# A change to a kernel

A Trainium2 kernel in raw Bass. Each change is traced through the code before it is run; then its result is given, and at the end why.

## The inputs

From the reference program:

~~~python
kernel_name = 'mk_prb_d1_jaxref_r8_0198f3'
~~~

The reference program's inputs, by name, type and shape:

~~~text
L0_attn_x: float32 [8, 512, 128]
L0_attn_Wq: float32 [128, 128]
L0_attn_bq: float32 [128]
L0_attn_Wk: float32 [128, 128]
L0_attn_bk: float32 [128]
L0_attn_Wv: float32 [128, 128]
L0_attn_bv: float32 [128]
L0_attn_Wo: float32 [128, 128]
L0_attn_bo: float32 [128]
L0_attn_attn_scale: float32 [1]
L0_ffn_Wr: float32 [128, 8]
L0_ffn_W1: float32 [8, 128, 512]
L0_ffn_b1: float32 [8, 512]
L0_ffn_W2: float32 [8, 512, 128]
L0_ffn_b2: float32 [8, 128]
L0_ffn_fw1: float32 [128, 512]
L0_ffn_fb1: float32 [512]
L0_ffn_fw2: float32 [512, 128]
L0_ffn_fb2: float32 [128]
~~~

## The kernel

This version passes the check below. Parts that the changes do not touch are left out, as marked.

~~~python
from contextlib import ExitStack
import concourse.bass as bass
from concourse import mybir
ALU = mybir.AluOpType
ACT = mybir.ActivationFunctionType
AX = mybir.AxisListType
F32 = mybir.dt.float32
BF16 = mybir.dt.bfloat16
I32 = mybir.dt.int32
P = 128
B, T = 8, 512
TOK = B * T
TPB = T // P
NT = TOK // P
H, D = 16, 8
G = 4
W = 32
CHUNK = 64
F = 512
FC = F // P
E, TOPK = 8, 2
CAP = max(int(1.25 * (1024 * TOPK / E)), 4)
# ... lines 23 to 27 left out
FAR = 1.0e6
# ... lines 29 to 34 left out
class Count:
    def __init__(self, sem, base=0):
        self.sem, self.base, self.n = sem, base, 0
    def inc(self, ins):
        self.n += 1
        ins.then_inc(self.sem, 1)
        return ins
    def wait(self, eng):
        eng.wait_ge(self.sem, self.base + self.n)
def moe_attention_kernel(nc, x, Wq, bq, Wk, bk, Wv, bv, Wo, bo, attn_scale,
# ... lines 45 to 47 left out
    xnT_d = nc.dram_tensor("xnT_d", (P, TOK), F32, kind="Internal").ap()
# ... lines 49 to 54 left out
    with ctx:
        def sb(name, shape, dt=F32, c=ctx):
            return c.enter_context(nc.sbuf_tensor(name, shape, dt))
        def banks(name, n, c, dt=F32):
            return c.enter_context(nc.psum_tensor(name, [P, n, 512], dt))
        def sem(name):
            return ctx.enter_context(nc.semaphore(name))
        s_pass = sem("waits_passed")
        x_all = sb("x_all", [P, NT, P])
        yfb_all = sb("yfb_all", [P, NT, P])
# ... lines 65 to 67 left out
        BC = [("b2", E * P), ("fb2", P), ("bv", P), ("bo", P)]
# ... lines 69 to 75 left out
        NBR = E * FC + FC + 2
        bT = sb("bT", [P, NBR])
        idx = sb("idx", [P, TOPK, NT], I32)
        wgt = sb("wgt", [P, TOPK + 1, NT])
        qT = sb("qT", [P, 2, H, T], BF16)
        kT = sb("kT", [P, 2, H, T], BF16)
        v_s = sb("v_s", [P, 2, TPB, H, W])
        g1 = sb("g1", [P, 2, TOPK, TPB, P])
# ... lines 84 to 102 stand in the diff
        rstd = sb("rstd", [P, NT], c=c1)
        mhalf = sb("mhalf", [P, NT], c=c1)
        qs = sb("qs", [P, 2, T], c=c1)
# ... lines 106 to 130 stand in the diff
        s_wl = sem("weights_loaded")
        s_rows = sem("rows_loaded")
        s_scl = sem("scale_loaded")
        s_bcr = sem("broadcast_rows_loaded")
        s_const = sem("consts_ready")
# ... lines 136 to 142 left out
        a_ld = [sem(f"qkx_loaded{i}") for i in range(2)]
# ... lines 144 to 161 left out
        s_xl = [sem(f"xnT_loaded{i}") for i in range(2)]
# ... lines 163 to 166 left out
        s_g = sem("gelu_done")
        s_y = sem("yfb_in_psum")
        s_yc = sem("yfb_copied")
        s_z = sem("shifted_logits")
        s_e = sem("exp_logits")
# ... lines 172 to 177 stand in the diff
        s_xtc = sem("xgT_ready")
        s_h2 = sem("expert_h_in_psum")
        s_g2 = sem("expert_gelu_done")
        s_y2 = sem("expert_y_in_psum")
        s_y2c = sem("expert_y_ready")
        s_yst = sem("expert_y_stores_done")
# ... lines 184 to 189 stand in the diff
                    r = 32 * a + D * c
                    sp.dma_start(qT[r:r + D, slot, :, :],
                                 qp_d[a].rearrange("(h d) t -> d h t", d=D)[:, :, bass.ds(nb * T, T)]).then_inc(sem, 16)
                    sp.dma_start(kT[r:r + D, slot, :, :],
                                 kp_d[c].rearrange("(h d) t -> d h t", d=D)[:, :, bass.ds(nb * T, T)]).then_inc(sem, 16)
# ... lines 195 to 202 stand in the diff
            def _(sp):
                sp.sem_inc(s_st[0], 1)
                sp.sem_inc(s_st[1], 1)
                sp.sem_inc(s_xst[0], 1)
                sp.sem_inc(s_xst[1], 1)
                for c in range(4):
                    t0 = c * NT // 4
                    sp.dma_start(x_all[:, t0:t0 + NT // 4, :],
                                 x_rows[t0 * P:(t0 + NT // 4) * P, :].rearrange("(n p) c -> p n c", p=P)).then_inc(s_x[c], 16)
                    if c == 0:
                        for n, w in enumerate((Wq, Wk, Wv, Wo)):
                            sp.dma_start(wn[:, n, :], w).then_inc(s_wn, 16)
                        sp.dma_start(brows[0:E * FC, :], b1.rearrange("e (c p) -> (e c) p", p=P)).then_inc(s_rows, 16)
                        sp.dma_start(brows[FB1C:FB1C + FC, :], fb1.rearrange("(c p) -> c p", p=P)).then_inc(s_rows, 16)
                        sp.dma_start(brows[BQC:BQC + 1, :], bq.rearrange("(a p) -> a p", a=1)).then_inc(s_rows, 16)
                        sp.dma_start(brows[BKC:BKC + 1, :], bk.rearrange("(a p) -> a p", a=1)).then_inc(s_rows, 16)
                        sp.dma_start(scale_s[:, :],
                                     attn_scale.rearrange("(a p) -> a p", a=1).to_broadcast([P, 1])).then_inc(s_scl, 16)
                        sp.dma_start(wr_s[:, :], Wr).then_inc(s_wl, 16)
                sp.dma_start(bc[:, 0:E * P],
                             b2.rearrange("(a e) p -> a (e p)", a=1).to_broadcast([P, E * P])).then_inc(s_bcr, 16)
                for name, v in (("fb2", fb2), ("bv", bv), ("bo", bo)):
                    sp.dma_start(bc[:, bc_at[name]:bc_at[name] + P],
                                 v.rearrange("(a p) -> a p", a=1).to_broadcast([P, P])).then_inc(s_bcr, 16)
                sp.dma_start(fw1_s[:, :], fw1).then_inc(b_w, 16)
# ... lines 228 to 240 left out
                for k in range(2):
                    sp.dma_start(kT[QROWS:SROWS, k, :, :].rearrange("p h (a t) -> p (h a) t", t=P),
                                 ones_bf[0:2, :].unsqueeze(1).to_broadcast([2, H * T // P, P])).then_inc(s_clq, 16)
                with sp.Fori(0, B // 2) as i:
                    for k in range(2):
# ... lines 246 to 248 left out
                        sp.dma_start(xnT_d[:, bass.ds(n * T, T)], xnT[:, k, :]).then_inc(s_xst[k], 16)
# ... lines 250 to 252 left out
                        sp.sem_inc(s_pass, 1)
                        for m, d in enumerate((qp_d, kp_d)):
                            sp.dma_start(d.rearrange("j p t -> p j t")[:, :, bass.ds(n * T, T)],
                                         parts[:, k, m, :, :]).then_inc(s_st[k], 16)
                for k in range(2):
# ... lines 258 to 269 stand in the diff
                ch = Count(s_c0)
                pool.sem_inc(s_xnc, 1)
                ch.inc(pool.memset(ident[:, :], 0.0))
                ch.inc(pool.memset(after_bf[:, :], 0.0))
                ch.inc(pool.memset(keep_min[:, :], HUGE))
                pool.memset(g1[:, :, :, :, :], 0.0).then_inc(s_zero, 1)
                pool.memset(ones_bf[:, :], 1.0).then_inc(s_const, 1)
                pool.memset(ones_nt[:, :], 1.0).then_inc(s_const, 1)
                ch.wait(pool)
                pool.affine_select(out=ident[:, :], in_=ident[:, :], compare_op=ALU.not_equal, fill=1.0,
                                   base=0, pattern=[[-1, P]], channel_multiplier=1).then_inc(s_const, 1)
                pool.affine_select(out=after_bf[:, :], in_=after_bf[:, :], compare_op=ALU.is_ge, fill=-1.0,
                                   base=0, pattern=[[1, P]], channel_multiplier=-1).then_inc(s_const, 1)
                for lo, base, step, channel, fill in ((CHUNK, -CHUNK, 0, 1, 0.0), (CHUNK, CHUNK, 1, -1, 0.0),
                                                      (0, 0, 1, -1, 0.0), (0, CHUNK - 1, 0, -1, HUGE)):
                    half = keep_min[:, lo:lo + CHUNK]
                    ch.inc(pool.affine_select(out=half, in_=half, compare_op=ALU.is_ge, fill=fill, base=base,
                                              pattern=[[step, CHUNK]], channel_multiplier=channel))
                    ch.wait(pool)
                for e in range(E):
                    ins = pool.memset(w8[:, e:e + 1], float(E - e))
                ins.then_inc(s_const, 1)
                ch.inc(pool.memset(mhalf[:, :], -0.5))
                ch.wait(pool)
# ... lines 294 to 297 left out
                def keep(i, k):
                    n = 2 * i + k
                    pool.wait_ge(s_xn, n + 1)
                    pool.tensor_copy(xn_all[:, bass.ds(n * TPB, TPB), :], xn_s[:, k, :, :]).then_inc(s_xnc, 1)
# ... lines 302 to 313 left out
                ch.wait(pool)
                pool.affine_select(out=ident_bf[:, :], in_=ident_bf[:, :], compare_op=ALU.not_equal, fill=1.0,
                                   base=0, pattern=[[-1, P]], channel_multiplier=1).then_inc(b_c, 1)
                for lo, base, step, channel, fill in ((0, 0, -1, 1, MASKED), (0, CHUNK - 1, 0, -1, MASKED),
# ... lines 318 to 321 left out
                    ch.wait(pool)
# ... lines 323 to 328 left out
            def _(dve):
# ... lines 330 to 333 left out
                def layer_norm(n, k, ch):
# ... lines 335 to 337 left out
                    for j in range(TPB):
                        ins = dve.tensor_scalar(xn_s[:, k, j, :],
# ... lines 340 to 345 left out
                    ch.wait(dve)
                    dve.sem_inc(s_xn, 1)
                def statistics(c):
                    tiles = range(c * NT // 4, (c + 1) * NT // 4)
                    dve.wait_ge(s_x[c], 16)
                    for t in tiles:
                        ins = dve.bn_stats(stats[:, t, :], x_all[:, t, :])
                    ins.then_inc(s_bs, 1)
                    dve.wait_ge(s_bs, 3 * c + 1)
                    for t in tiles:
                        ins = dve.bn_aggr(mv[:, t, :], stats[:, t, :])
                    ins.then_inc(s_bs, 1)
                    dve.wait_ge(s_bs, 3 * c + 2)
                    dve.tensor_scalar(vare[:, tiles[0]:tiles[-1] + 1], mv[:, tiles[0]:tiles[-1] + 1, 1], EPS, None,
                                      ALU.add).then_inc(s_bs, 1)
                def batch(i, k, ch, last=False):
                    n = 2 * i + k
                    for m, col in ((0, BQC), (1, BKC)):
                        dve.wait_ge(s_qk, 2 * n + m + 1)
                        if m == 0:
                            dve.tensor_scalar(qs[:, m, :], pq[:, m, :], bT[:, col:col + 1], scale_s[:, :],
                                              ALU.add, ALU.mult).then_inc(s_qs, 1)
                        else:
                            dve.tensor_scalar(qs[:, m, :], pq[:, m, :], bT[:, col:col + 1], None,
                                              ALU.add).then_inc(s_qs, 1)
# ... lines 371 to 378 left out
                    dve.tensor_copy(logits[:, bass.ds(n * TPB, TPB), :],
                                    pl[:, 0, 0:TPB * E].rearrange("p (j e) -> p j e", e=E)).then_inc(s_lc, 1)
# ... lines 381 to 386 left out
                def fallback_out(f):
                    dve.wait_ge(s_y, f + 1)
                    dve.tensor_tensor(yfb_all[:, bass.ds((2 * f + 1) * TPB, TPB), :],
                                      py[:, 0, :].rearrange("p (j c) -> p j c", c=P),
                                      bcast("fb2").unsqueeze(1).to_broadcast([P, TPB, P]), ALU.add).then_inc(s_yc, 1)
                PER = 2 * TPB
                ch = Count(s_dv)
# ... lines 394 to 396 left out
                assert ch.n == PER // 2
# ... lines 398 to 400 left out
                batch(0, 0, Count(s_dv, PER // 2))
# ... lines 402 to 404 left out
                with dve.Fori(0, B // 2 - 1) as i:
                    cl = Count(s_dv, PER + i * PER)
                    batch(i, 1, cl)
                    batch(i, 2, cl)
                    assert cl.n == PER
                batch(B // 2 - 1, 1, None, last=True)
# ... lines 411 to 481 stand in the diff
                act.activation(wT[:, :, :], pq[:, 0, :].rearrange("p (w c) -> p w c", c=P), ACT.Copy).then_inc(s_wtc, 1)
                act.wait_ge(s_wt, 2)
                act.activation(bT[:, :], pl[:, 0, 0:NBR], ACT.Copy).then_inc(s_wtc, 1)
                act.sem_inc(s_g, 1)
# ... lines 486 to 489 left out
                def gelus(i, k, chunks):
                    for c in chunks if k == 1 else ():
                        act.wait_ge(s_h, FC * i + c + 1)
                        act.activation(hfb[:, c, :], ph[:, c % 2, :], ACT.Gelu,
                                       bias=bT[:, FB1C + c:FB1C + c + 1]).then_inc(s_g, 1)
# ... lines 495 to 514 left out
                act.activation(pr[:, :, :], tmp[:, :, :], ACT.Exp).then_inc(s_e, 1)
            @block.tensor
            def _(pe):
# ... lines 518 to 524 left out
                pe.transpose(pl[:, 0, 0:NBR], brows[:, :], ident[0:NBR, 0:NBR]).then_inc(s_wt, 1)
                def fb_first(f, chunks):
                    for c in chunks:
                        if c >= 2:
                            pe.wait_ge(s_g, FC * f + c)
                        pe.matmul(ph[:, c % 2, :], fw1_s[:, c * P:(c + 1) * P], xnT[:, 1, :],
                                  start=True, stop=True).then_inc(s_h, 1)
                def fb_second(f, tiles):
                    if 0 in tiles:
                        pe.wait_ge(s_g, FC * f + FC + 1)
                        pe.wait_ge(s_yc, f + 1)
                    for t in tiles:
                        for c in range(FC):
                            mm = pe.matmul(py[:, 0, t * P:(t + 1) * P], hfb[:, c, t * P:(t + 1) * P],
                                           fw2_s[:, c, :], start=(c == 0), stop=(c == FC - 1))
                    if TPB - 1 in tiles:
                        mm.then_inc(s_y, 1)
# ... lines 542 to 546 left out
                def batch(i, k, last=False):
# ... lines 548 to 553 left out
                    for j in range(TPB):
                        mm = pe.matmul(pl[:, 0, j * E:(j + 1) * E], xnT[:, k % 2, j * P:(j + 1) * P], wr_s[:, :],
                                       start=True, stop=True)
                    mm.then_inc(s_lg, 1)
                    if k == 1:
                        fb_first(i, (0, 1))
                    elif k == 2:
                        fb_second(i, (0, 1))
                    if not last:
                        transpose_xn(n + 1, k + 1)
                    if k == 1:
                        fb_first(i, (2, 3))
                    elif k == 2:
                        fb_second(i, (2, 3))
                transpose_xn(0, 0)
                pe.wait_ge(s_wl, 16)
                pe.wait_ge(s_wtc, 2)
                batch(0, 0)
                pe.wait_ge(b_w, 32)
                with pe.Fori(0, B // 2 - 1) as i:
                    for k in (1, 2):
# ... lines 575 to 591 stand in the diff
        hT = sb("hT", [P, 2, FC, CAP], c=cm)
# ... lines 593 to 599 stand in the diff
        cp = sb("cp", [P, 2, 8, P], BF16, c=cm)
        half = sb("half", [P, 2, HS, 8, P // 2], BF16, c=cm)
        quarter = sb("quarter", [P, HS, 8, P // 4], BF16, c=cm)
        eighth = sb("eighth", [P, HS, 8, P // 8], BF16, c=cm)
        negm = sb("negm", [P, H, TPB], c=cm)
        shift = sb("shift", [P, 2, H, TPB], BF16, c=cm)
        shT = sb("shT", [P, 2, P], BF16, c=cm)
        pm = banks("pm", 6, cm)
# ... lines 608 to 613 stand in the diff
        b_m = sem("b_block_maxima")
        b_cp = sem("b_odd_slot_copied")
        b_h = sem("b_odd_slot_halved")
        b_q = sem("b_odd_maxima_steps")
        b_n = sem("b_negated_maxima")
        b_hi = sem("b_shift_high")
        b_sh = sem("b_shift_ready")
        b_t = sem("b_shift_in_psum")
        b_tc = sem("b_shiftT_ready")
        b_st = [sem(f"b_shift_stored{i}") for i in range(2)]
        def slot_pieces(s):
            out, at = [], 0
            for h in range(H):
                for qt in range(TPB):
                    done, n = 0, TPB - qt
                    while done < n:
                        g = at // 8
                        m = min(n - done, 4 - at % 4)
                        if g == s:
                            out.append((h, qt, qt + done, m, at % 8))
                        at += m
                        done += m
            return out
        with cm, nc.Block() as block:
            @block.sync
            def _(sp):
                def next_qk(p, k):
                    sp.wait_ge(b_s, p * NS + NS)
                    sp.sem_inc(s_pass, 1)
                    load_qk(sp, B - 2 - p + 2 * k, k, b_ld[k])
                HB = B // 4
                with sp.Fori(1, HB) as i:
                    for k in range(2):
# ... lines 647 to 653 stand in the diff
                        next_qk(B // 2 + 2 * i + k, k)
                        for j in range(2):
                            e = 2 * (2 * i + k) + j
                            sp.wait_ge(s_y2, e + 1)
                            sp.sem_inc(s_pass, 1)
                            sp.dma_start(w1_s[:, j, :], W1.rearrange("e d f -> (e d) f")[bass.ds(e * P, P), :]).then_inc(s_we[j], 16)
                            sp.dma_start(w2_s[:, j, :, :],
                                         W2.rearrange("e f d -> (e f) d")[bass.ds(e * F, F), :].rearrange("(c p) n -> p c n", p=P)).then_inc(s_we[j], 16)
                            sp.dma_start(xg_s[:, j, 0:2, :],
                                         xg_d[bass.ds(e * CAP, 2 * P), :].rearrange("(s p) c -> p s c", p=P)).then_inc(s_we[j], 16)
                            sp.dma_start(xg_s[0:CAP - 2 * P, j, 2, :],
                                         xg_d[bass.ds(e * CAP + 2 * P, CAP - 2 * P), :]).then_inc(s_we[j], 16)
                sp.wait_ge(b_st[1], 16 * (B // 2) + 1)
                load_shifts(sp, 0, 0)
            @block.gpsimd
            def _(pool):
                pool.sem_inc(s_yst, 2)
# ... lines 671 to 676 stand in the diff
                            out=xg_d[:, :], out_offset=bass.IndirectOffsetOnAxis(ap=idx[:, a, t:t + 1], axis=0),
                            in_=xn_all[:, t, :], in_offset=None,
                            bounds_check=SLOTS - 1, oob_is_err=False).then_inc(s_sc, 16)
                with pool.Fori(0, E // 2) as i:
                    for k in range(2):
                        e = 2 * i + k
                        pool.wait_ge(s_y2c, e + 2)
                        pool.dma_start(y_d[bass.ds(e * CAP, 2 * P), :].rearrange("(s p) c -> p s c", p=P),
                                       y_s[:, k, 0:2, :]).then_inc(s_ys[k], 16)
                        pool.dma_start(y_d[bass.ds(e * CAP + 2 * P, CAP - 2 * P), :],
                                       y_s[0:CAP - 2 * P, k, 2, :]).then_inc(s_ys[k], 16)
# ... lines 688 to 690 left out
            def _(dve):
# ... lines 692 to 696 left out
                def odd_maxima(n, k, h, step):
                    dve.wait_ge(b_q, 3 * (2 * n + h) + step + 4)
                    if step == 0:
# ... lines 700 to 705 left out
                    else:
                        odd = blkmax[:, k, :].rearrange("p (t o b) -> p t o b", o=2, b=8)[:, HS * h:HS * (h + 1), 1, :]
                        dve.tensor_reduce(odd, eighth[:, :, :, :], AX.X, ALU.max).then_inc(b_q, 1)
# ... lines 709 to 712 left out
                def row_maxima(n, k):
                    dve.wait_ge(b_q, 6 * n + 4)
                    dve.wait_ge(b_m, n * (NS // 2) + 2)
                    dve.wait_ge(b_sh, n + 1)
                    v, at = blkmax[:, 1 - k, :].rearrange("p (h b) -> p h b", h=H), 0
                    for qt in range(TPB):
                        ins = dve.tensor_reduce(negm[:, :, qt], v[:, :, at:at + TPB - qt], AX.X, ALU.max, negate=True)
                        at += TPB - qt
                        ins.then_inc(b_n, 1)
# ... lines 722 to 737 left out
                def maxima(n, k, extra):
                    for s in range(NS):
                        if s % 2 == 0:
                            dve.wait_ge(b_s, 2 * NS + n * NS + s + 1)
                            dve.tensor_reduce(blkmax[:, k, s * 8:s * 8 + 8],
                                              pm[:, slot_bank(s):slot_bank(s) + 2, :].rearrange("p a (b c) -> p (a b) c", c=P),
                                              AX.X, ALU.max).then_inc(b_m, 1)
                            if s >= 2:
                                halve(n, s // 2 - 1)
                            finish(n, k, s)
                        if s in (12, 14, 16):
                            odd_maxima(n, k, 0, (s - 12) // 2)
                        if s in extra:
                            extra[s]()
                def expert_out(e, j):
                    dve.wait_ge(s_y2, e + 3)
                    dve.wait_ge(s_yst, e + 1)
                    dve.tensor_tensor(y_s[:, j, 0:2, :], py[:, 0, 0:2 * P].rearrange("p (s c) -> p s c", c=P),
                                      bc[:, bass.ds(e * P, P)].unsqueeze(1).to_broadcast([P, 2, P]), ALU.add)
                    dve.tensor_tensor(y_s[0:CAP - 2 * P, j, 2, :], py[0:CAP - 2 * P, 0, 2 * P:3 * P],
                                      bc[0:CAP - 2 * P, bass.ds(e * P, P)], ALU.add).then_inc(s_y2c, 1)
                def fallback_out(n):
                    dve.wait_ge(s_y, B // 2 + n + 1)
# ... lines 761 to 767 stand in the diff
                with dve.Fori(0, B // 4) as i:
                    for k in range(2):
                        n = 2 * i + k
                        maxima(B // 2 + n, k, {9: lambda: expert_out(2 * n, 0),
                                               19: lambda: expert_out(2 * n + 1, 1)})
# ... lines 773 to 775 left out
            def _(act):
# ... lines 777 to 781 left out
                def shift_rows(n, k, i):
# ... lines 783 to 785 left out
                    act.dma_start(sh_d.rearrange("b r t -> (b r) t")[bass.ds((B + 1 - n - 2 * k) * P, P), :], shT[:, k, :]).then_inc(b_st[k], 16)
                def copy_odd(n, s):
                    act.wait_ge(b_s, 2 * NS + n * NS + s + 1)
# ... lines 789 to 791 left out
                def gelu(e, j, c):
                    act.wait_ge(s_h2, FC * e + c + 1)
                    act.activation(hT[:, j, c, :], ph[:, c % 2, 0:CAP], ACT.Gelu,
                                   bias=bT[:, bass.ds(B1C + e * FC + c, 1)]).then_inc(s_g2, 1)
                with act.Fori(0, B // 4) as i:
                    for k in range(2):
                        n = 2 * i + k
                        for s in range(1, NS, 2):
                            copy_odd(n, s)
                            if s in FB1:
                                c = FB1.index(s)
                                act.wait_ge(s_h, FC * (B // 2 + n) + c + 1)
                                act.activation(hf[:, c, :], ph[:, c % 2, :], ACT.Gelu,
                                               bias=bT[:, FB1C + c:FB1C + c + 1]).then_inc(s_g, 1)
# ... lines 806 to 827 left out
            def _(pe):
                pe.sem_inc(b_s, 2 * NS)
# ... lines 830 to 832 left out
                def scores(n, k, s):
                    pe.wait_ge(b_cp if s % 2 else b_m, n * (NS // 2) + s // 2 + 1)
# ... lines 835 to 841 left out
                    for h, qt, kt, m, at in slot_pieces(s):
                        bank, c0 = slot_bank(s) + at // 4, (at % 4) * P
# ... lines 844 to 852 left out
                def batch_maxima(n, k, i, between):
                    pe.wait_ge(b_ld[k], 16 * 18 * (i + 1))
                    for s in range(NS):
                        scores(n, k, s)
                        for piece in between.get(s, ()):
                            piece()
                        if s == TS:
                            transpose_shifts(n)
                def fb_first(n, k, i, c):
                    if c == 0:
                        pe.wait_ge(s_xl[k], 16 * i + 16)
                        pe.wait_ge(s_yc, B // 2 + n + 1)
                    elif c == 1:
# ... lines 866 to 872 stand in the diff
                        pe.wait_ge(s_g, FC * (B // 2 + n) + FC + h)
                    for c in range(FC // 2 * h, FC // 2 * (h + 1)):
                        mm = pe.matmul(py[:, 0, t * P:(t + 1) * P], hf[:, c, t * P:(t + 1) * P],
                                       fw2_s[:, c, :], start=(c == 0), stop=(c == FC - 1))
                    if t == TPB - 1 and h == 1:
                        mm.then_inc(s_y, 1)
                def ex_turn(e, j, n):
                    pe.wait_ge(s_we[j], 64 * n + 64)
                    pe.wait_ge(s_g2, FC * e + 1)
                    pe.wait_ge(b_tc, B // 2 + n + 1)
                    for s, (s0, rows) in enumerate(ST):
                        mm = pe.transpose(p_turn[:, s0:s0 + rows], xg_s[0:rows, j, s, :], ident[0:rows, 0:rows])
                    mm.then_inc(s_xt, 1)
                def ex_first(e, j, c):
# ... lines 887 to 890 left out
                    elif c >= 2:
                        pe.wait_ge(s_g2, FC * e + c)
                    pe.matmul(ph[:, c % 2, 0:CAP], w1_s[:, j, c * P:(c + 1) * P], xgT[:, j, :],
                              start=True, stop=True).then_inc(s_h2, 1)
                def ex_second(e, j, s, h):
                    if s == 0:
                        pe.wait_ge(s_g2, FC * e + FC + h)
                    s0, n = ST[s]
                    for c in range(FC // 2 * h, FC // 2 * (h + 1)):
                        mm = pe.matmul(py[0:n, 0, s * P:(s + 1) * P], hT[:, j, c, s0:s0 + n],
# ... lines 901 to 916 stand in the diff
                        between = {}
                        for j in range(2):
                            e, o = 2 * n + j, EX0[j]
                            between.setdefault(o, []).append(lambda e=e, j=j: ex_turn(e, j, n))
                            for c in range(FC):
                                between.setdefault(o + 1 + c, []).append(lambda e=e, j=j, c=c: ex_first(e, j, c))
                            for s in range(len(ST)):
                                for h in range(2):
                                    at = min(o + 5 + 2 * s + h, o + 9)
                                    between.setdefault(at, []).append(lambda e=e, j=j, s=s, h=h: ex_second(e, j, s, h))
                        between.setdefault(TS, []).append(lambda: pe.wait_ge(s_g2, FC * (2 * n + 2) + 1))
                        batch_maxima(B // 2 + n, k, i + B // 4, between)
                transpose_shifts(B)
        c12.close()
        c2 = ExitStack()
        pb = sb("pb", [P, RING, UNIT], c=c2)
        o_raw = sb("o_raw", [P, 2, T], c=c2)
        rd = sb("rd", [P, 2, TPB, G], c=c2)
        oq = sb("oq", [P, 2, TPB, H, D], c=c2)
        oT = sb("oT", [P, T], c=c2)
# ... lines 937 to 979 left out
        with c2, nc.Block() as block:
            @block.sync
            def _(sp):
                sp.wait_ge(b_st[0], 16 * (B // 2) + 17)
                load_shifts(sp, 1, 1)
                with sp.Fori(1, B // 2) as i:
                    for k in range(2):
# ... lines 987 to 993 left out
                        sp.dma_start(xT2[:, k, :], xnT_d[:, bass.ds(n * T, T)]).then_inc(a_ld[k], 16)
            @block.gpsimd
            def _(pool):
                pool.sem_inc(a_ost, 2)
                STEPS = 8
                def rest(i, k):
# ... lines 1000 to 1002 left out
                    def step(ins):
                        ch.inc(ins)
                        ch.wait(pool)
# ... lines 1006 to 1056 left out
            def _(dve):
# ... lines 1058 to 1061 left out
                def new_v(n, k):
                    dve.wait_ge(a_v, n + 3)
                    dve.tensor_tensor(v_s[:, k % 2, :, :, 0:D],
                                      pv[:, 0, :].rearrange("p (j h d) -> p j h d", h=H, d=D),
                                      bcast("bv").rearrange("p (h d) -> p h d", d=D).unsqueeze(1).to_broadcast([P, TPB, H, D]),
                                      ALU.add).then_inc(a_vc, 1)
# ... lines 1068 to 1084 left out
                def normalise(gg, k, g):
# ... lines 1086 to 1088 left out
                    dve.reciprocal(rd[:, g % 2, :, :], o4[:, :, :, D]).then_inc(a_rd, 1)
                    dve.wait_ge(a_rd, gg + 1)
                    for j in range(TPB):
                        ins = dve.tensor_tensor(oq[:, k % 2, j, g * G:(g + 1) * G, :], o4[:, j, :, 0:D],
                                                rd[:, g % 2, j, :].unsqueeze(2).to_broadcast([P, G, D]), ALU.mult)
                    ins.then_inc(a_oq, 1)
# ... lines 1095 to 1097 left out
                def result(n, k):
# ... lines 1099 to 1101 left out
                    dve.tensor_tensor(res[:, k % 2, :, :], pv[:, 0, :].rearrange("p (j c) -> p j c", c=P),
                                      acc[:, k % 2, :, :], ALU.add).then_inc(a_res, 1)
# ... lines 1104 to 1131 left out
            def _(pe):
# ... lines 1133 to 1187 left out
                def group(i, k, g, behind=NGR):
                    before = (i, k - (g == 0), (g - 1) % NGR)
                    if g == 0:
                        pe.wait_ge(a_ld[k % 2], 16 * 20 * (i + k // 2) + 32)
# ... lines 1192 to 1222 left out
def kernel(**inputs):
# ... lines 1224 to 1229 left out
    for name in _INS:
        a = _np.ascontiguousarray(inputs[name])
        arrays[f"in_{name}_dram"] = a
        args.append(nc.dram_tensor(f"in_{name}_dram", a.shape, _mybir.dt.from_np(a.dtype), kind="ExternalInput").ap())
    for i, (shape, dtype) in enumerate(_OUTS):
        dt = _mybir.dt.from_np(_np.dtype(dtype))
        args.append(nc.dram_tensor(f"out_{i}_dram", shape, dt, kind="ExternalOutput").ap())
# ... lines 1237 to 1239 left out
~~~

## The check

Each version is built for the chip and then run in the instruction-level simulator with its race detector on. The run must end, and the outputs must be finite and agree with the reference within bounds. A version can fail by a data race, a semaphore race, a deadlock, NaN or inf, wrong values, a read of memory that it has not written, or a refusal by the build. The simulator fills memory that was never written with NaN and refuses most reads of bytes that still belong to an earlier tile.

## Change 1, to the kernel above

~~~diff
--- before.py
+++ after.py
@@ -84,19 +84,32 @@
         xT2 = sb("xT2", [P, 2, T])
         c12 = ctx.enter_context(ExitStack())
         xn_all = sb("xn_all", [P, NT, P], c=c12)
-        xT1 = sb("xT1", [P, 2, T], c=c12)
         fw1_s = sb("fw1_s", [P, F], c=c12)
         fw2_s = sb("fw2_s", [P, FC, P], c=c12)
         hide = sb("hide", [P, P], BF16, c=c12)
         ident_bf = sb("ident_bf", [P, P], BF16, c=c12)
+        route = sb("route", [P, 3, NT * E], c=c12)
+        logits, pr, tmp = (route[:, j, :].rearrange("p (n e) -> p n e", e=E) for j in range(3))
+        ones_bf = sb("ones_bf", [P, P], BF16, c=c12)
+        after_bf = sb("after_bf", [P, P], BF16, c=c12)
+        tmp2 = sb("tmp2", [P, NT, E], c=c12)
+        m1 = sb("m1", [P, NT, E], c=c12)
+        m2 = sb("m2", [P, NT, E], c=c12)
+        assign = sb("assign", [P, NT, E], c=c12)
+        slotk = sb("slotk", [P, NT, E], c=c12)
+        w8 = sb("w8", [P, E], c=c12)
+        rsm = sb("rsm", [P, 8, NT], c=c12)
+        elig = sb("elig", [P, 2, NT], BF16, c=c12)
+        escan = sb("escan", [P, 2, NT], BF16, c=c12)
+        ones_nt = sb("ones_nt", [P, NT], c=c12)
+        ovf = sb("ovf", [P, NT], c=c12)
+        mx, sm, p1, p2, fb, fbn, t1, t2 = (rsm[:, j, :] for j in range(8))
         c1 = ExitStack()
         hfb = sb("hfb", [P, FC, T], c=c1)
         xn_s = sb("xn_s", [P, 2, TPB, P], c=c1)
         xnT = sb("xnT", [P, 2, T], c=c1)
         wr_s = sb("wr_s", [P, E], c=c1)
         brows = sb("brows", [NBR, P], c=c1)
-        ones_bf = sb("ones_bf", [P, P], BF16, c=c1)
-        after_bf = sb("after_bf", [P, P], BF16, c=c1)
         stats = sb("stats", [P, NT, 6], c=c1)
         mv = sb("mv", [P, NT, 2], c=c1)
         vare = sb("vare", [P, NT], c=c1)
@@ -106,25 +119,10 @@
         rem = sb("rem", [P, 2, T], c=c1)
         wn = rem[:, 0, :].rearrange("p (w c) -> p w c", w=4)
         parts = sb("parts", [P, 2, 2, NPARTS, T], BF16, c=c1)
-        logits = sb("logits", [P, NT, E], c=c1)
-        pr = sb("pr", [P, NT, E], c=c1)
-        tmp = sb("tmp", [P, NT, E], c=c1)
-        tmp2 = sb("tmp2", [P, NT, E], c=c1)
-        m1 = sb("m1", [P, NT, E], c=c1)
-        m2 = sb("m2", [P, NT, E], c=c1)
-        assign = sb("assign", [P, NT, E], c=c1)
-        slotk = sb("slotk", [P, NT, E], c=c1)
-        w8 = sb("w8", [P, E], c=c1)
-        rsm = sb("rsm", [P, 8, NT], c=c1)
-        elig = sb("elig", [P, 2, NT], BF16, c=c1)
-        escan = sb("escan", [P, 2, NT], BF16, c=c1)
-        ones_nt = sb("ones_nt", [P, NT], c=c1)
-        ovf = sb("ovf", [P, NT], c=c1)
         pt = banks("pt", 1, c1)
         pq = banks("pq", 2, c1)
         pl = banks("pl", 1, c1)
         ph = banks("ph", 2, c1)
-        pw = banks("pw", 1, c1)
         py = banks("py", 1, c1)
         s_x = [sem(f"x_loaded{i}") for i in range(4)]
         s_wn = sem("wn_loaded")
@@ -172,6 +170,8 @@
         s_el = sem("eligible_ready")
         s_rk = sem("rank_in_psum")
         s_ix = sem("slots_ready")
+        s_rc = sem("routing_chain")
+        s_rr = sem("ranks_read")
         s_sc = sem("rows_scattered")
         s_we = [sem(f"expert_loaded{i}") for i in range(2)]
         s_xt = sem("xgT_in_psum")
@@ -184,6 +184,8 @@
         s_ys = [sem(f"expert_y_stored{i}") for i in range(2)]
         def bcast(name, n=P):
             return bc[:, bc_at[name]:bc_at[name] + n]
+        def bc8(a):
+            return a.unsqueeze(2).to_broadcast([P, NT, E])
         def load_qk(sp, nb, slot, sem):
             for a in range(NPARTS):
                 for c in range(NPARTS):
@@ -195,8 +197,6 @@
         def load_shifts(sp, n, k):
             sp.dma_start(qT[QROWS:SROWS, k, :, :],
                          sh_d.rearrange("b (a r) t -> (b a) (r t)", a=2)[bass.ds(2 * n, 2), :].rearrange("a (h t) -> a h t", h=H)).then_inc(a_ld[k], 16)
-        def rank_bank(e):
-            return (pl if e % 2 else pw)[:, 0, 0:NT]
         B1C, FB1C, BQC, BKC = 0, E * FC, E * FC + FC, E * FC + FC + 1
         with c1, nc.Block() as block:
             @block.sync
@@ -258,12 +258,10 @@
                     sp.wait_ge(s_st[k], 32 * (B // 2) + 1)
                     sp.wait_ge(s_xst[k], 16 * (B // 2) + 1)
                 for j in range(2):
-                    sp.dma_start(xT1[:, j, :], xnT_d[:, 2 * j * T:(2 * j + 1) * T]).then_inc(s_xl[j], 16)
+                    sp.dma_start(xT2[:, j, :], xnT_d[:, 2 * j * T:(2 * j + 1) * T]).then_inc(s_xl[j], 16)
                 sp.wait_ge(s_clq, 16 * (2 * NPARTS * 2 + 2))
                 for slot in range(2):
                     load_qk(sp, B - 2 + slot, slot, b_ld[slot])
-                for k in range(2):
-                    sp.dma_start(xT2[:, k, :], xnT_d[:, k * T:(k + 1) * T]).then_inc(a_ld[k], 16)
                 sp.wait_ge(s_xgz, 32)
             @block.gpsimd
             def _(pool):
@@ -411,71 +409,11 @@
                 ch = Count(s_dv, PER * (B // 2))
                 dve.wait_ge(s_lc, B + 1)
                 dve.wait_ge(s_const, 5)
-                def bc8(a):
-                    return a.unsqueeze(2).to_broadcast([P, NT, E])
-                mx, sm, p1, p2, fb, fbn, t1, t2 = (rsm[:, j, :] for j in range(8))
-                w8b = w8[:, :].unsqueeze(1).to_broadcast([P, NT, E])
-                def step(ins):
-                    ch.inc(ins)
-                    ch.wait(dve)
-                ch.inc(dve.memset(fb, 0.0))
-                step(dve.tensor_reduce(mx, logits[:, :, :], AX.X, ALU.max))
+                dve.memset(fb, 0.0)
+                ch.inc(dve.tensor_reduce(mx, logits[:, :, :], AX.X, ALU.max))
+                ch.wait(dve)
                 dve.tensor_tensor(tmp[:, :, :], logits[:, :, :], bc8(mx), ALU.subtract).then_inc(s_z, 1)
                 fallback_out(B // 2 - 1)
-                dve.wait_ge(s_e, 1)
-                step(dve.tensor_reduce(sm, pr[:, :, :], AX.X, ALU.add))
-                step(dve.reciprocal(sm, sm))
-                step(dve.tensor_tensor(pr[:, :, :], pr[:, :, :], bc8(sm), ALU.mult))
-                for m, p, mask in ((0, p1, m1), (1, p2, m2)):
-                    step(dve.tensor_reduce(p, pr[:, :, :], AX.X, ALU.max))
-                    step(dve.tensor_tensor(tmp[:, :, :], pr[:, :, :], bc8(p), ALU.is_equal))
-                    step(dve.tensor_tensor(tmp[:, :, :], tmp[:, :, :], w8b, ALU.mult))
-                    step(dve.tensor_reduce(t1, tmp[:, :, :], AX.X, ALU.max))
-                    step(dve.tensor_tensor(mask[:, :, :], tmp[:, :, :], bc8(t1), ALU.is_equal))
-                    if m == 0:
-                        step(dve.scalar_tensor_tensor(out=pr[:, :, :], in0=mask[:, :, :], scalar=-2.0,
-                                                      in1=pr[:, :, :], op0=ALU.mult, op1=ALU.add))
-                step(dve.tensor_tensor(assign[:, :, :], m1[:, :, :], m2[:, :, :], ALU.add))
-                step(dve.tensor_tensor(t1, p1, p2, ALU.add))
-                step(dve.tensor_scalar(t1, t1, 1e-9, None, ALU.max))
-                step(dve.reciprocal(t1, t1))
-                ch.inc(dve.tensor_tensor(p1, p1, t1, ALU.mult))
-                ch.inc(dve.tensor_tensor(p2, p2, t1, ALU.mult))
-                def slots_of(e):
-                    ch.inc(dve.tensor_scalar(slotk[:, :, e], rank_bank(e), float(e * CAP - 1), None, ALU.add))
-                for e in range(E):
-                    a = e % 2
-                    step(dve.scalar_tensor_tensor(out=elig[:, a, :], in0=fb, scalar=0.0, in1=assign[:, :, e],
-                                                  op0=ALU.is_equal, op1=ALU.mult))
-                    dve.tensor_tensor_scan(escan[:, a, :], ones_nt[:, :], elig[:, a, :], 0.0,
-                                           ALU.mult, ALU.add).then_inc(s_el, 1)
-                    if e > 0:
-                        slots_of(e - 1)
-                    dve.wait_ge(s_rk, e + 1)
-                    step(dve.scalar_tensor_tensor(out=ovf[:, :], in0=rank_bank(e), scalar=float(CAP),
-                                                  in1=elig[:, a, :], op0=ALU.is_gt, op1=ALU.mult))
-                    step(dve.tensor_tensor(fb, fb, ovf[:, :], ALU.max))
-                slots_of(E - 1)
-                ch.inc(dve.tensor_scalar(fbn, fb, -1.0, 1.0, ALU.mult, ALU.add))
-                step(dve.tensor_copy(wgt[:, 2, :], fb))
-                both = ((0, p1, m1, tmp, t1), (1, p2, m2, tmp2, t2))
-                for m, p, mask, prod, t in both:
-                    ch.inc(dve.tensor_tensor(prod[:, :, :], slotk[:, :, :], mask[:, :, :], ALU.mult))
-                ch.wait(dve)
-                for m, p, mask, prod, t in both:
-                    ch.inc(dve.tensor_reduce(t, prod[:, :, :], AX.X, ALU.add))
-                    ch.inc(dve.tensor_tensor(wgt[:, m, :], p, fbn, ALU.mult))
-                ch.wait(dve)
-                for m, p, mask, prod, t in both:
-                    ch.inc(dve.tensor_tensor(t, t, fbn, ALU.mult))
-                ch.wait(dve)
-                for m, p, mask, prod, t in both:
-                    ch.inc(dve.scalar_tensor_tensor(out=t, in0=fb, scalar=FAR, in1=t, op0=ALU.mult, op1=ALU.add))
-                ch.wait(dve)
-                for m, p, mask, prod, t in both:
-                    ch.inc(dve.tensor_copy(idx[:, m, :], t))
-                ch.wait(dve)
-                dve.sem_inc(s_ix, 1)
             @block.scalar
             def _(act):
                 act.wait_ge(s_wt, 1)
@@ -575,17 +513,13 @@
                         batch(i, k)
                 batch(B // 2 - 1, 1, last=True)
                 fb_second(B // 2 - 1, range(TPB))
-                for e in range(E):
-                    a = e % 2
-                    pe.wait_ge(s_el, e + 1)
-                    pe.matmul(rank_bank(e), ones_bf[:, :], escan[:, a, :], start=True, stop=False)
-                    pe.matmul(rank_bank(e), after_bf[:, :], elig[:, a, :], start=False, stop=True).then_inc(s_rk, 1)
         NS = H * 10 // 8
         HS = NS // 4
         TS = 17
         EX0 = (0, 10)
         FB1 = (1, 3, 5, 7)
         FB2 = 9
+        CAP0 = 7
         def slot_bank(s):
             return 4 if s % 2 else 2 * (s // 2 % 2)
         cm = ExitStack()
@@ -593,7 +527,8 @@
         hf = hT[:, :, :, :].rearrange("p j c t -> p (j c t)")[:, 0:FC * T].rearrange("p (c t) -> p c t", c=FC)
         w1_s = sb("w1_s", [P, 2, F], c=cm)
         w2_s = sb("w2_s", [P, 2, FC, P], c=cm)
-        xg_s = sb("xg_s", [P, 2, 3, P], c=cm)
+        assert NT * E == 2 * P
+        xg_s = route[:, :, :].rearrange("p j n -> p (j n)").rearrange("p (k s c) -> p k s c", s=3, c=P)
         xgT = sb("xgT", [P, 2, CAP], c=cm)
         y_s = sb("y_s", [P, 2, 3, P], c=cm)
         blkmax = sb("blkmax", [P, 2, H * 10], c=cm)
@@ -608,6 +543,7 @@
         ph = banks("ph2", 2, cm)
         py = ph[:, 0:1, :]
         p_turn = ph[:, 1, 0:CAP]
+        p_rank = ph[:, 1, 0:NT]
         p_shift = ph[:, 1, 0:P // 2].bitcast(BF16)
         b_i = sem("b_first_maxima_ready")
         b_s = sem("b_scores_in_psum")
@@ -647,7 +583,10 @@
                         next_qk(2 * i + k, k)
                         sp.wait_ge(s_y, B // 2 - 1 + 2 * i + k)
                         sp.sem_inc(s_pass, 1)
-                        sp.dma_start(xT1[:, k, :], xnT_d[:, bass.ds((4 * i + 2 * k) * T, T)]).then_inc(s_xl[k], 16)
+                        sp.dma_start(xT2[:, k, :], xnT_d[:, bass.ds((4 * i + 2 * k) * T, T)]).then_inc(s_xl[k], 16)
+                for k in range(2):
+                    sp.wait_ge(s_y, B - 1 + k)
+                    sp.dma_start(xT2[:, k, :], xnT_d[:, k * T:(k + 1) * T]).then_inc(a_ld[k], 16)
                 sp.wait_ge(s_sc, 16 * TOPK * NT)
                 with sp.Fori(0, HB) as i:
                     for k in range(2):
@@ -671,6 +610,7 @@
                 pool.memset(cp[:, 1, :, :], 0.0).then_inc(b_i, 1)
                 pool.memset(half[:, 1, 0:HS - 1, :, :].bitcast(F32), 0.0).then_inc(b_i, 1)
                 pool.memset(blkmax[:, 1, :], 0.0).then_inc(b_i, 1)
+                pool.wait_ge(s_ix, 1)
                 for t in range(NT):
                     for a in range(TOPK):
                         pool.indirect_dma_start(
@@ -761,7 +701,90 @@
                     dve.tensor_tensor(yfb_all[:, bass.ds(2 * n * TPB, TPB), :],
                                       py[:, 0, :].rearrange("p (j c) -> p j c", c=P),
                                       bcast("fb2").unsqueeze(1).to_broadcast([P, TPB, P]), ALU.add).then_inc(s_yc, 1)
-                with dve.Fori(0, B // 4) as i:
+                ch = Count(s_rc)
+                def step(ins):
+                    ch.inc(ins)
+                    ch.wait(dve)
+                def normalise_probs():
+                    dve.wait_ge(s_e, 1)
+                    step(dve.tensor_reduce(sm, pr[:, :, :], AX.X, ALU.add))
+                    step(dve.reciprocal(sm, sm))
+                    step(dve.tensor_tensor(pr[:, :, :], pr[:, :, :], bc8(sm), ALU.mult))
+                w8b = w8[:, :].unsqueeze(1).to_broadcast([P, NT, E])
+                def best(p):
+                    step(dve.tensor_reduce(p, pr[:, :, :], AX.X, ALU.max))
+                    step(dve.tensor_tensor(tmp[:, :, :], pr[:, :, :], bc8(p), ALU.is_equal))
+                def first_of_equals(mask):
+                    step(dve.tensor_tensor(tmp[:, :, :], tmp[:, :, :], w8b, ALU.mult))
+                    step(dve.tensor_reduce(t1, tmp[:, :, :], AX.X, ALU.max))
+                    step(dve.tensor_tensor(mask[:, :, :], tmp[:, :, :], bc8(t1), ALU.is_equal))
+                def without_best():
+                    step(dve.scalar_tensor_tensor(out=pr[:, :, :], in0=m1[:, :, :], scalar=-2.0,
+                                                  in1=pr[:, :, :], op0=ALU.mult, op1=ALU.add))
+                    step(dve.tensor_reduce(p2, pr[:, :, :], AX.X, ALU.max))
+                def second_best():
+                    step(dve.tensor_tensor(tmp[:, :, :], pr[:, :, :], bc8(p2), ALU.is_equal))
+                def weights():
+                    ch.inc(dve.tensor_tensor(assign[:, :, :], m1[:, :, :], m2[:, :, :], ALU.add))
+                    step(dve.tensor_tensor(t1, p1, p2, ALU.add))
+                    step(dve.tensor_scalar(t1, t1, 1e-9, None, ALU.max))
+                    step(dve.reciprocal(t1, t1))
+                    ch.inc(dve.tensor_tensor(p1, p1, t1, ALU.mult))
+                    step(dve.tensor_tensor(p2, p2, t1, ALU.mult))
+                def overflow(e):
+                    dve.wait_ge(s_rk, e + 1)
+                    ch.inc(dve.scalar_tensor_tensor(out=ovf[:, :], in0=p_rank, scalar=float(CAP),
+                                                    in1=elig[:, e % 2, :], op0=ALU.is_gt, op1=ALU.mult))
+                    dve.tensor_scalar(slotk[:, :, e], p_rank, float(e * CAP - 1), None, ALU.add).then_inc(s_rr, 1)
+                    ch.wait(dve)
+                    step(dve.tensor_tensor(fb, fb, ovf[:, :], ALU.max))
+                def eligible(e):
+                    step(dve.scalar_tensor_tensor(out=elig[:, e % 2, :], in0=fb, scalar=0.0, in1=assign[:, :, e],
+                                                  op0=ALU.is_equal, op1=ALU.mult))
+                    dve.tensor_tensor_scan(escan[:, e % 2, :], ones_nt[:, :], elig[:, e % 2, :], 0.0,
+                                           ALU.mult, ALU.add).then_inc(s_el, 1)
+                both = ((0, p1, m1, tmp, t1), (1, p2, m2, tmp2, t2))
+                def chosen_slots():
+                    dve.wait_ge(s_rr, E)
+                    ch.inc(dve.tensor_scalar(fbn, fb, -1.0, 1.0, ALU.mult, ALU.add))
+                    ch.inc(dve.tensor_copy(wgt[:, 2, :], fb))
+                    for m, p, mask, prod, t in both:
+                        ch.inc(dve.tensor_tensor(prod[:, :, :], slotk[:, :, :], mask[:, :, :], ALU.mult))
+                    ch.wait(dve)
+                def kept_slots():
+                    for m, p, mask, prod, t in both:
+                        ch.inc(dve.tensor_reduce(t, prod[:, :, :], AX.X, ALU.add))
+                        ch.inc(dve.tensor_tensor(wgt[:, m, :], p, fbn, ALU.mult))
+                    ch.wait(dve)
+                def skip_others():
+                    for m, p, mask, prod, t in both:
+                        ch.inc(dve.tensor_tensor(t, t, fbn, ALU.mult))
+                    ch.wait(dve)
+                    for m, p, mask, prod, t in both:
+                        ch.inc(dve.scalar_tensor_tensor(out=t, in0=fb, scalar=FAR, in1=t, op0=ALU.mult, op1=ALU.add))
+                    ch.wait(dve)
+                    for m, p, mask, prod, t in both:
+                        ch.inc(dve.tensor_copy(idx[:, m, :], t))
+                    ch.wait(dve)
+                    dve.sem_inc(s_ix, 1)
+                def routing(s):
+                    for at, piece in enumerate((normalise_probs, lambda: best(p1), lambda: first_of_equals(m1),
+                                                without_best, second_best, lambda: first_of_equals(m2), weights)):
+                        if s == at:
+                            piece()
+                    if CAP0 < s <= CAP0 + E:
+                        overflow(s - CAP0 - 1)
+                    if CAP0 <= s < CAP0 + E:
+                        eligible(s - CAP0)
+                    if s >= CAP0 + E:
+                        for at, piece in enumerate((chosen_slots, kept_slots, skip_others)):
+                            if s == CAP0 + E + at:
+                                piece()
+                first = {s: lambda s=s: routing(s) for s in range(NS - 2)}
+                first[18] = lambda: fallback_out(0)
+                maxima(0, 0, first)
+                maxima(1, 1, {18: lambda: fallback_out(1)})
+                with dve.Fori(1, B // 4) as i:
                     for k in range(2):
                         n = 2 * i + k
                         maxima(n, k, {18: lambda: fallback_out(n)})
@@ -866,7 +889,7 @@
                         pe.wait_ge(b_tc, n + 1)
                     else:
                         pe.wait_ge(s_g, FC * (B // 2 + n) + c)
-                    pe.matmul(ph[:, c % 2, :], fw1_s[:, c * P:(c + 1) * P], xT1[:, k, :],
+                    pe.matmul(ph[:, c % 2, :], fw1_s[:, c * P:(c + 1) * P], xT2[:, k, :],
                               start=True, stop=True).then_inc(s_h, 1)
                 def fb_second(n, t, h):
                     if t == 0:
@@ -901,16 +924,27 @@
                                        w2_s[:, j, c, :], start=(c == 0), stop=(c == FC - 1))
                     if s == len(ST) - 1 and h == 1:
                         mm.then_inc(s_y2, 1)
-                with pe.Fori(0, B // 4) as i:
-                    for k in range(2):
-                        n = 2 * i + k
-                        between = {}
-                        for c in range(FC):
-                            between[FB1[c]] = [lambda n=n, k=k, i=i, c=c: fb_first(n, k, i, c)]
-                        for t in range(TPB):
-                            for h in range(2):
-                                between.setdefault(FB2 + 2 * t + h, []).append(lambda n=n, t=t, h=h: fb_second(n, t, h))
-                        batch_maxima(n, k, i, between)
+                def rank(e):
+                    pe.wait_ge(s_el, e + 1)
+                    if e == 0:
+                        pe.wait_ge(s_g, FC * (B // 2) + FC + 1)
+                    pe.matmul(p_rank, ones_bf[:, :], escan[:, e % 2, :], start=True, stop=False)
+                    pe.matmul(p_rank, after_bf[:, :], elig[:, e % 2, :], start=False, stop=True).then_inc(s_rk, 1)
+                def with_fallback(i, k, between):
+                    n = 2 * i + k
+                    for c in range(FC):
+                        between.setdefault(FB1[c], []).append(lambda c=c: fb_first(n, k, i, c))
+                    for t in range(TPB):
+                        for h in range(2):
+                            between.setdefault(FB2 + 2 * t + h, []).append(lambda t=t, h=h: fb_second(n, t, h))
+                    batch_maxima(n, k, i, between)
+                first = {CAP0 + 2 + e: [lambda e=e: rank(e)] for e in range(E)}
+                first.setdefault(TS, []).append(lambda: pe.wait_ge(s_rr, E))
+                with_fallback(0, 0, first)
+                with_fallback(0, 1, {})
+                with pe.Fori(1, B // 4) as i:
+                    for k in range(2):
+                        with_fallback(i, k, {})
                 with pe.Fori(0, B // 4) as i:
                     for k in range(2):
                         n = 2 * i + k
~~~

### Trace

1. The hunks, in diff order.
   - Allocation: `xT1` goes. `route` (holding `logits, pr, tmp`) and the routing buffers, `ones_bf` and `after_bf` move from `c1` to `c12`. PSUM `pw` goes.
   - New semaphores `s_rc` and `s_rr`; `bc8` is hoisted; `rank_bank` goes.
   - Block 1 sync: the fallback loads go to `xT2`, and the attention's `xT2` loads leave.
   - Block 1 vector and tensor: routing after the shifted logits, and the rank matmuls, leave.
   - `CAP0 = 7`; `xg_s` becomes a view of `route`; `p_rank = ph[:, 1, 0:NT]`.
   - Block 2 sync: `xT2` loads with waits on `s_y`. Gpsimd: `pool.wait_ge(s_ix, 1)`.
   - Block 2 vector: routing pieces run in batch 0. Tensor: `rank(e)` runs in batch 0; batches 0 and 1 are peeled.

2. Sizes. NT = 32, E = 8, so `route` is 3·256 = 768 fp32 = 2·3·128, and the `xg_s` view matches. In block 2 the moved buffers other than `route` add 5·1024 + 32 + 1024 + 4·128 + 2·256 = 7200 bytes. `route` replaces `xg_s` evenly and `xT1` gives back 4096, for a net +3104 bytes. The total cannot be formed because allocations at lines 65-75 are left out. The printed block 2 tensors come to about 196 KiB against about 208 usable. PSUM is 7 banks in block 1 and 6 + 2 in block 2.

3. Can `xg_s` loads overwrite routing data still in use? SP writes after `sp.wait_ge(s_sc, 16 * TOPK * NT)`. The scatters that raise `s_sc` follow `pool.wait_ge(s_ix, 1)`, and DVE raises `s_ix` after the final `ch.wait(dve)` of `skip_others`. ACT's exp into `pr` precedes through `s_e`. That chain closes it.

4. `xT2` as fallback input. Batch n ends with `s_y` = 4 + n + 1. SP in its loop, i = 1, k = 0, waits 4 - 1 + 2 = 5, so batch 0 has read slot 0. At k = 1 it waits 6, batch 1. The late attention loads wait 7 (batch 2, slot 0) and 8 (batch 3, slot 1). Each slot is free by then. Could these waits starve batch 3 or 4? Batches 2 and 3 had their q/k loads in the i = 1 trip, so `s_y` = 8 needs nothing later from SP; batch 4's loads then follow, only later.

5. `a_ld` totals: xT2 and shifts still give 32 per slot before the attention, matching `16 * 20 * (i + k // 2) + 32` at trip 0. Any other waits on `a_ld` would be in left-out lines.

6. PSUM bank `ph[:, 1]`. Fallback chunks c = 1 and 3 use it at s = 3 and 7. `rank(0)` at s = 9 waits `FC * (B // 2) + FC + 1` = 21, which is 1 initial + 16 of block 1 + 4 gelus of batch 0. So ACT has finished reading. `fb_second` runs at s = 9..16 in bank `ph[:, 0]`, a different bank, so its open accumulation and DVE's read of `p_rank` do not meet. The Trainium skill's PSUM page puts collisions and the `first_mm` clearing per bank and quadrant.

7. Does `rank(e+1)` overwrite `p_rank` before `slotk` of e is read? `overflow(e)` issues the ovf op, then the `slotk` read with `s_rr`, then waits only on `s_rc`. Next comes `eligible(e+1)`, whose scan raises `s_el` to e + 2, the value `rank(e+1)` waits for. The scan is later than the `slotk` read on the VectorE queue, and before it come the fb max and elig ops, each completed and waited. The skill states that queue is strict FIFO, and the memory-to-SBUF drain between ops holds the next start until the pipe empties. The passing code relies on one increment for several DVE ops too, as in `expert_out`. The PE write is therefore behind the read.

8. After rank 7, `transpose_shifts` writes `p_shift` in the same bank at s = 17. The entry at TS, `pe.wait_ge(s_rr, E)`, runs before it, and `s_rr` = 8 only after the last `slotk` read. Batch 1's c = 1 then waits `b_tc`.

9. Deadlock between DVE and PE: DVE stops at s = 8 + e for `s_rk` = e + 1, which PE gives after `scores(9+e)`.
   - e = 0: `scores(9)` waits `b_cp` ≥ 5; ACT's copies through slot 7 serve it, with halves done by DVE no later than s = 4 to 8.
   - e = 3: `scores(12)` waits `b_m` ≥ 7. `row_maxima`'s `n * (NS // 2) + 2` implies 2 initial counts, so five reductions (s = 0..8) are enough; DVE stands at 11.
   - e = 7: `scores(16)` waits 9, seven reductions to s = 12; DVE stands at 15.
   
   `rank(e)` waits `s_el` = e + 1 from `eligible(e)` at s = 7 + e, already issued. No cycle appears in the printed lines; `finish` and ACT's lines 806-827 are left out.

10. Routing dataflow. Pieces at s = 0..6 give sm, m1, p2, m2 and weights; `eligible(0)` is at 7; `overflow(7)` and `chosen_slots` at 15; kept at 16; skip at 17, before `first[18]`. `elig[e % 2]` and `escan` are rewritten at e + 2, after `s_rk` e + 1 was waited, so PE's reads are over. `fb` was zeroed in block 1 ahead of the counted `mx` reduce. `ones_nt`, `w8`, `ones_bf` and `after_bf` are covered by `dve.wait_ge(s_const, 5)`. Each dependent DVE read follows a `ch.wait`. In `overflow`, the `slotk` op's own `s_rr` is not waited by DVE until `chosen_slots` waits `s_rr` ≥ 8, which covers it.

11. Operand rules: the ovf op has one PSUM input and one SBUF input, all starting at partition 0. The rank output is 32 fp32 columns in one bank.

12. Pool in block 2: the `b_i` memsets stand before the new `s_ix` wait, so DVE and PE can start and produce `s_ix`. Where block 1 may have waited on `s_ix` is not printed; a surviving wait there would hang, but no printed line shows one. Uses of `pw` in left-out lines likewise cannot be seen.

13. Weighing: no printed line yields a fault. The riskiest new access is the shared `p_rank` bank, closed by the scan's `s_el` behind the `slotk` read and by `s_rr` before the shift transposes. The residual risks are space and hidden waits. The forecast is a pass.

Verdict before the run: it passes the check (chance of passing: 73 in 100).

### Result

The version passed the check.

## Why change 1 passed

A near version failed with a data race:

~~~text
PsumBankConflict: PSUM bank conflict (core 0): PE WRITE(ph2) and the earlier DVE READ(ph2) both use PSUM bank 7, partitions 0-31, and nothing orders them: the earlier instruction is DVE instruction #250 and engine PE is only synchronized with DVE instructions through #249.
Prior Instruction I-1696 : DVE TensorScalarPtr out=[dt.float32@ovf_set:[[32, 128], [1, 32]]] in=[dt.float32@ph2_set+512:[[1024, 128], [1, 32]], 320, dt.bfloat16@elig_set+32:[[64, 128], [1, 32]]] op0=AluOpType.is_gt reverse0=False op1=AluOpType.mult reverse1=False apply_transpose=False is_tensor_scalar_addr=False is_scalar_tensor_tensor=True is_tensor_tensor_scan=False negate_second_output=False  update:S[routing_chain]++1
[cut]
~~~

From that version to this one:

~~~diff
--- before.py
+++ after.py
@@ -734,7 +734,8 @@
                 def overflow(e):
                     dve.wait_ge(s_rk, e + 1)
+                    ch.inc(dve.scalar_tensor_tensor(out=ovf[:, :], in0=p_rank, scalar=float(CAP),
+                                                    in1=elig[:, e % 2, :], op0=ALU.is_gt, op1=ALU.mult))
                     dve.tensor_scalar(slotk[:, :, e], p_rank, float(e * CAP - 1), None, ALU.add).then_inc(s_rr, 1)
-                    step(dve.scalar_tensor_tensor(out=ovf[:, :], in0=p_rank, scalar=float(CAP),
-                                                  in1=elig[:, e % 2, :], op0=ALU.is_gt, op1=ALU.mult))
+                    ch.wait(dve)
                     step(dve.tensor_tensor(fb, fb, ovf[:, :], ALU.max))
                 def eligible(e):
~~~

The tightest place is bank `ph[:, 1]`, which `p_rank` shares with `p_shift`. DVE reads it twice in each `overflow(e)`. For e = 0 to 6 the next `rank` waits for `s_el`, which the scan raises after `ch.wait(dve)`. After `overflow(7)` no scan follows, and the only printed guard is `first.setdefault(TS, []).append(lambda: pe.wait_ge(s_rr, E))`. That wait covers both reads only because the increment of `s_rr` sits on the later one, the `slotk` read. The ovf read was issued before it, and the Trainium skill's page on TensorE states that VectorE's queue is strict FIFO.

The near version issued the `slotk` read with `s_rr` first and the ovf read after it. Its message names the ovf read, DVE instruction #250 (`is_gt`, in1 `elig_set+32`, so an odd e), while PE is synchronized only through #249, which fits the `slotk` read. For e = 7, `s_rr` = 8 let PE write bank 7 while the ovf read was unordered. The PE writer's line is cut; it is likely the shift transposes. The rule is in the message: a PSUM bank access by another engine must be ordered. The skill's PSUM page makes it a real collision if the two accesses happen at the same time.

On a chip. No chip run of this version is shown, and a pass in the simulator leaves that open.

The trace in hindsight. Steps 7 and 8 decided it: the ovf read precedes the `slotk` read, and `s_rr` guards the shift transposes. Step 8 closed only "the last `slotk` read" and never asked about the ovf read at e = 7.

False: step 2, "about 196 KiB"; the printed block 2 tensors sum to 203,576 bytes, about 199 KiB. False: step 7, "holds the next start until the pipe empties"; the Trainium skill's VectorE page says an op that is not held starts earlier, and these operands all start in quadrant 0. The order rests on FIFO and the waits.

Step 9 guessed the initial counts of `b_m` and rested on left-out `finish` and ACT lines; steps 2 and 12 left space and hidden waits open. The pass settles these for the build and simulator.

To carry over. When two reads of one PSUM bank on the same engine release it to another engine through one semaphore, check that the increment sits on the last read issued or on a later compute instruction of that engine, above all in the final trip, where the next trip's other waits are missing.
